# Graph convolution, skip-step LSTM and residual graph layer over 64 batches

A Trainium2 kernel in raw Bass, and a series of changes to it. Each change is traced through the code, then its result is given.

The kernel handles 64 batches in four groups of 16, each split into two streams of eight that own four PSUM banks apiece. Per group it normalises X into H0, runs two graph convolutions (U, Z, Y and the split HH/HL), runs 22 LSTM units over skips 1 to 4, adds the transposed result to X, normalises into H3, and applies a three-part adjacency layer whose output is added to X and stored. That last layer of one group is interleaved with the LSTM units of the next, in pieces placed by the STEADY and LATE plans. TensorE does the matmuls, ScalarE the activations and the U and UK copies, VectorE the statistics and most adds and splits, Pool the inverse square roots, the constants, the weight splits and the addition of BIAS to X, and the sync engine the DMAs. Counting semaphores are the only order between engines; TensorE, ScalarE and VectorE run groups 1 and 2 in `Fori` loops.

## The inputs

The reference program's inputs, by name, type and shape:

~~~text
x: float32 [64, 128, 128]
adj: float32 [128, 128]
L0_gnn_Wg0: float32 [128, 128]
L0_gnn_bg0: float32 [128]
L0_gnn_Wg1: float32 [128, 128]
L0_gnn_bg1: float32 [128]
L0_gnn_Wih: float32 [4, 512, 128]
L0_gnn_Whh: float32 [4, 512, 128]
L0_gnn_bih: float32 [4, 512]
L0_gnn_bhh: float32 [4, 512]
L1_gnn_W: float32 [3, 128, 128]
L1_gnn_bias: float32 [128]
~~~

## The kernel

This version passes the check below.

~~~python
from collections import namedtuple
from contextlib import ExitStack
import concourse.bass as bass
from concourse import mybir
F32 = mybir.dt.float32
F32R = mybir.dt.float32r
ALU = mybir.AluOpType
ACT = mybir.ActivationFunctionType
B, T, D = 64, 128, 128
G = 16
GROUPS = B // G
HB = G // 2
STREAMS = 2
PACK = 512 // T
QUARTERS = 4
HBANKS = HB // PACK
EPS = 1e-5
ADJ_PARTS = 3
I, F, C, O = range(4)
FIRST_STEP = (I, C, O)
LATER_STEP = (I, C, F, O)
F_READ = LATER_STEP.index(F) + 1
SKIPS = (1, 2, 3, 4)
def lstm_units():
    units = []
    for p in SKIPS:
        chunks = max(1, (T // p) * HB // 512)
        nw = (T // p) // chunks
        for c in range(chunks):
            for j in range(p):
                for s in range(STREAMS):
                    units.append((p, s, j, c * nw, nw, FIRST_STEP if j == 0 else LATER_STEP))
    return units
UNITS = lstm_units()
GATES_BEFORE = [sum(len(u[5]) for u in UNITS[:k]) for k in range(len(UNITS) + 1)]
GATES = GATES_BEFORE[-1]
STEPS_OF = [2 if u[5] == FIRST_STEP else 4 for u in UNITS]
STEPS_BEFORE = [sum(STEPS_OF[:k]) for k in range(len(UNITS) + 1)]
STEPS = STEPS_BEFORE[-1]
def last_unit(k, s):
    return next((n for n in range(k - 1, -1, -1) if UNITS[n][1] == s), None)
LAST_OF = [last_unit(len(UNITS), s) for s in range(STREAMS)]
ADJP, OUTP = "adj", "out"
Plan = namedtuple("Plan", [
    "at",
    "after_f",
    "chunks",
    "read_after",
    "read_ahead",
    "out_before",
])
def both(n):
    return (ADJP, n), (OUTP, n - 1)
START = {(1, 1): ((ADJP, 0),), (2, 0): both(1), (2, 1): both(2), (2, 2): both(3),
         (3, 0): both(4), (3, 1): both(5), (3, 2): both(6)}
STEADY = Plan(
    at={**START, (4, 0): both(7), (4, 1): both(8), (4, 2): both(9), (5, 0): both(10), (5, 1): ((OUTP, 10),),
        (7, 4): ((ADJP, 11),), (9, 0): both(12), (10, 1): ((OUTP, 12),),
        (13, 4): ((ADJP, 13),), (15, 0): both(14), (15, 2): both(15), (16, 1): ((OUTP, 15),)},
    after_f=(11, 13), chunks=((0, 3), (3, 3), (6, 3), (9, 2), (11, 2), (13, 3)),
    read_after={2: 0, 3: 1, 4: 2, 5: 3}, read_ahead={10: 4, 16: 5}, out_before={7: 4, 11: 5, 17: 6})
LATE = Plan(
    at={**START, (4, 0): ((OUTP, 6),), (7, 4): ((ADJP, 7),), (9, 0): both(8), (10, 1): ((OUTP, 8),),
        (13, 4): ((ADJP, 9),), (15, 0): both(10), (15, 2): both(11), (16, 1): ((OUTP, 11),)},
    after_f=(7, 9), chunks=((0, 3), (3, 3), (6, 1), (7, 2), (9, 3), (12, 4)),
    read_after={2: 0, 3: 1, 4: 2}, read_ahead={10: 3, 16: 4}, out_before={7: 3, 11: 4, 17: 5})
CHUNKS = len(STEADY.chunks)
TAIL = range(LATE.chunks[-1][0], G)
NORM_AT, SPLIT_AT = 0, 2
CELL_EARLY = (1, 2, 15)
def chunk_of(plan, n):
    c = next(c for c, (first, size) in enumerate(plan.chunks) if first <= n < first + size)
    return c, n == plan.chunks[c][0], n == sum(plan.chunks[c]) - 1
LN_STATS_AT = {4 + k: range(3 * k, min(3 * k + 3, G)) for k in range(6)}
LN_COMBINE_AT = 10
LN_APPLY_AT = {12 + k: (2 * k, 2 * k + 1) for k in range(G // 2)}
LN_RELU_AT = {15: 0, 19: 1}
def program(nc, x_tbd, adj_t, wg0, bg0_col, wg1, bg1, wih_t, whh_t, bih_t, bhh_t, w_l1, bias, out_tbd):
    with ExitStack() as ctx:
        def sb(name, shape, dt=F32):
            return ctx.enter_context(nc.sbuf_tensor(name, shape, dt))
        def sem(name):
            return ctx.enter_context(nc.semaphore(name))
        X = sb("X", [T, B, D])
        H0 = sb("H0", [T, G, D])
        H3 = sb("H3", [T, G, D])
        H3H = sb("H3H", [T, HB, D], F32R)
        H3L = sb("H3L", [T, HB, D], F32R)
        U = sb("U", [128, STREAMS, HB * T])
        Z = sb("Z", [128, STREAMS, HB * T])
        Y = sb("Y", [T, STREAMS, HB * D])
        UK = sb("UK", [128, 4, ADJ_PARTS * T])
        HH = sb("HH", [128, STREAMS, T, HB], F32R)
        HL = sb("HL", [128, STREAMS, T, HB], F32R)
        SH = sb("SH", [128, STREAMS, 512], F32R)
        SL = sb("SL", [128, STREAMS, 512], F32R)
        GT = sb("GT", [128, STREAMS, 4, 512])
        CS = sb("CS", [128, STREAMS, 512])
        IC = sb("IC", [128, STREAMS, 512])
        TC = sb("TC", [128, STREAMS, 512])
        HT = sb("HT", [128, STREAMS, 512])
        WI = sb("WI", [D, 4, 4 * D])
        WH = sb("WH", [D, 3, 4 * D])
        WIH = sb("WIH", [D, 4, 4 * D], F32R)
        WIL = sb("WIL", [D, 4, 4 * D], F32R)
        WHH = sb("WHH", [D, 3, 4 * D], F32R)
        WHL = sb("WHL", [D, 3, 4 * D], F32R)
        ADJ = sb("ADJ", [T, T])
        ADJ3 = sb("ADJ3", [T, ADJ_PARTS, T])
        ADJ3H = sb("ADJ3H", [T, ADJ_PARTS, T], F32R)
        ADJ3L = sb("ADJ3L", [T, ADJ_PARTS, T], F32R)
        WG0 = sb("WG0", [D, D])
        WG1 = sb("WG1", [D, D])
        WL1 = sb("WL1", [D, ADJ_PARTS, D])
        BG0 = sb("BG0", [D, 1])
        BG0T = sb("BG0T", [D, T])
        BG1 = sb("BG1", [T, D])
        BIAS = sb("BIAS", [T, D])
        BI = sb("BI", [D, 16])
        BH = sb("BH", [D, 16])
        BG = sb("BG", [D, 16])
        ONES = sb("ONES", [T, D])
        IDENT = sb("IDENT", [128, 128])
        IDENTR = sb("IDENTR", [128, 128], F32R)
        ST1 = sb("ST1", [T, G, 6])
        MINUS1 = sb("MINUS1", [T, G])
        SHIFT1 = sb("SHIFT1", [T, G])
        VE1 = sb("VE1", [T, G])
        RS1 = sb("RS1", [T, G])
        ST2 = sb("ST2", [T, G, 6])
        MINUS2 = sb("MINUS2", [T, G])
        SHIFT2 = sb("SHIFT2", [T, HB])
        LN = sb("LN", [T, 5, G])
        VE2 = sb("VE2", [T, G])
        RS2 = sb("RS2", [T, G])
        NHALF = sb("NHALF", [T, G])
        PS = ctx.enter_context(nc.psum_tensor("PS", [128, 8, 512], F32))
        x_quarter = [sem(f"x_quarter{q}") for q in range(QUARTERS)]
        x_rest = sem("x_rest")
        w_adj = sem("w_adj")
        w_gcn = sem("w_gcn")
        w_lstm = sem("w_lstm")
        w_late = sem("w_late")
        consts = sem("consts")
        split_w = sem("split_w")
        bias_ready = sem("bias_ready")
        rowsum_mm = sem("rowsum_mm")
        bn1 = sem("bn1")
        ln_step = sem("ln_step")
        var1 = sem("var1")
        rs1 = sem("rs1")
        shift1 = sem("shift1")
        norm1 = sem("norm1")
        h0_first = sem("h0_first")
        h0_ready = sem("h0_ready")
        u_mm = sem("u_mm")
        u_sb = sem("u_sb")
        z_mm = sem("z_mm")
        z_sb = sem("z_sb")
        h1_ready = sem("h1_ready")
        y_mm = sem("y_mm")
        y_sb = sem("y_sb")
        out_ready = sem("out_ready")
        v_mm = sem("v_mm")
        h_high = sem("h_high")
        h_low = sem("h_low")
        gate_mm = sem("gate_mm")
        gate_act = sem("gate_act")
        lstm_step = sem("lstm_step")
        cell_ready = sem("cell_ready")
        tanh_ready = sem("tanh_ready")
        h_out = sem("h_out")
        t_mm = sem("t_mm")
        x2_ready = sem("x2_ready")
        bn2 = sem("bn2")
        var2 = sem("var2")
        rs2 = sem("rs2")
        shift2 = sem("shift2")
        norm2 = sem("norm2")
        h3_first = sem("h3_first")
        h3_high = sem("h3_high")
        h3_second = sem("h3_second")
        xb_ready = sem("xb_ready")
        uk_mm = sem("uk_mm")
        uk_sb = sem("uk_sb")
        out_mm = sem("out_mm")
        stored = sem("stored")
        COMBINE = 5
        def bank(s, n):
            return PS[:, 4 * s + n, :]
        def as_batches(ap):
            return ap.rearrange("p (b t) -> p b t", b=PACK)
        def windows(h, s, p, j, w0, nw):
            first = p * w0 + j
            return h[:, s, first:first + p * (nw - 1) + 1:p, :]
        def wait_apart(eng, sem, count, met, met_count):
            count = count if isinstance(count, int) else eng.snap(count)
            eng.wait_ge(met, met_count)
            eng.wait_ge(sem, count)
        block = ctx.enter_context(nc.Block())
        @block.sync
        def _(sp):
            for q in range(QUARTERS):
                part = slice(q * G // QUARTERS, (q + 1) * G // QUARTERS)
                sp.dma_start(X[:, part, :], x_tbd[:, part, :]).then_inc(x_quarter[q], 16)
                if q == 0:
                    sp.dma_start(ADJ[:, :], adj_t).then_inc(w_adj, 16)
            sp.dma_start(WG0[:, :], wg0).then_inc(w_gcn, 16)
            sp.dma_start(BG0[:, :], bg0_col).then_inc(w_gcn, 16)
            sp.dma_start(WG1[:, :], wg1).then_inc(w_gcn, 16)
            sp.dma_start(BG1[:, :], bg1.rearrange("(a n) -> a n", a=1).broadcast_to([T, D])).then_inc(w_gcn, 16)
            sp.dma_start(BI[:, :], bih_t).then_inc(w_gcn, 16)
            sp.dma_start(BH[:, :], bhh_t).then_inc(w_gcn, 16)
            sp.dma_start(WI[:, :, :], wih_t).then_inc(w_lstm, 16)
            sp.dma_start(WH[:, :, :], whh_t).then_inc(w_lstm, 16)
            sp.dma_start(WL1[:, :, :], w_l1).then_inc(w_late, 16)
            sp.dma_start(BIAS[:, :], bias.rearrange("(a n) -> a n", a=1).broadcast_to([T, D])).then_inc(w_late, 16)
            for g in range(1, GROUPS):
                sp.dma_start(X[:, g * G:(g + 1) * G, :], x_tbd[:, g * G:(g + 1) * G, :]).then_inc(x_rest, 16)
            def store(i, plan):
                for c, (first, size) in enumerate(plan.chunks):
                    sp.wait_ge(out_ready, CHUNKS * i + c + 1)
                    part = bass.ds(i * G + first, size)
                    sp.dma_start(out_tbd[:, part, :], X[:, part, :]).then_inc(stored, 16)
            with sp.Fori(0, GROUPS - 2) as i:
                store(i, STEADY)
            store(GROUPS - 2, LATE)
            store(GROUPS - 1, STEADY)
            sp.wait_ge(stored, 16 * GROUPS * CHUNKS)
        @block.gpsimd
        def _(pool):
            pool.memset(ONES[:, :], 1.0).then_inc(consts, 1)
            pool.memset(NHALF[:, :], -0.5).then_inc(consts, 1)
            def rstd(ve, var, count, rs, done, lo, hi):
                pool.wait_ge(var, count)
                pool.tensor_tensor(rs[:, lo:hi], ve[:, lo:hi], NHALF[:, lo:hi], ALU.pow).then_inc(done, 1)
            pool.wait_ge(consts, 2)
            for q in range(QUARTERS):
                part = slice(q * G // QUARTERS, (q + 1) * G // QUARTERS)
                rstd(VE1, var1, 2 * q + 2, RS1, rs1, part.start, part.stop)
                pool.wait_ge(rs1, q + 1)
                pool.tensor_tensor(SHIFT1[:, part], MINUS1[:, part], RS1[:, part], ALU.mult).then_inc(shift1, 1)
            pool.wait_ge(w_lstm, 32)
            done = 0
            for p in range(4):
                pairs = [(WI[:, p, :], WIH[:, p, :], WIL[:, p, :])]
                if p:
                    pairs.append((WH[:, p - 1, :], WHH[:, p - 1, :], WHL[:, p - 1, :]))
                for w, high, low in pairs:
                    pool.tensor_copy(high, w).then_inc(split_w, 1)
                    done += 1
                    pool.wait_ge(split_w, done)
                    pool.tensor_tensor(low, w, high.bitcast(F32), ALU.subtract).then_inc(split_w, 1)
                    done += 1
            pool.memset(IDENT[:, :], 0.0).then_inc(consts, 1)
            pool.wait_ge(consts, 3)
            pool.affine_select(out=IDENT[:, :], in_=IDENT[:, :], compare_op=ALU.not_equal, fill=1.0,
                               base=0, pattern=[[-1, 128]], channel_multiplier=1).then_inc(consts, 1)
            pool.wait_ge(consts, 4)
            pool.tensor_copy(IDENTR[:, :], IDENT[:, :]).then_inc(consts, 1)
            pool.wait_ge(w_adj, 16)
            for k, (op, sign) in enumerate(((ALU.is_equal, 1), (ALU.is_gt, 1), (ALU.is_gt, -1))):
                pool.affine_select(out=ADJ3[:, k, :], in_=ADJ[:, :], compare_op=op, fill=0.0,
                                   base=0, pattern=[[-sign, T]], channel_multiplier=sign).then_inc(consts, 1)
            pool.wait_ge(consts, 8)
            pool.tensor_copy(ADJ3H[:, :, :], ADJ3[:, :, :]).then_inc(consts, 1)
            pool.wait_ge(consts, 9)
            pool.tensor_tensor(ADJ3L[:, :, :], ADJ3[:, :, :], ADJ3H[:, :, :].bitcast(F32),
                               ALU.subtract).then_inc(consts, 1)
            pool.wait_ge(w_late, 32)
            def group(i, more):
                if more:
                    rstd(VE1, var1, 2 * (QUARTERS + i + 1), RS1, rs1, 0, G)
                for s in range(STREAMS):
                    rstd(VE2, var2, 2 * STREAMS * i + 2 * s + 2, RS2, rs2, HB * s, HB * s + HB)
                    if s == 0:
                        pool.wait_ge(rs2, STREAMS * i + 1)
                        pool.tensor_tensor(SHIFT2[:, :], MINUS2[:, 0:HB], RS2[:, 0:HB], ALU.mult).then_inc(shift2, 1)
                for s in range(STREAMS):
                    if s == 0:
                        pool.wait_ge(h3_first, HB * i + HB)
                    else:
                        pool.wait_ge(norm2, HB * i + HB)
                    part = bass.ds(i * G + s * HB, HB)
                    pool.tensor_tensor(X[:, part, :], X[:, part, :],
                                       BIAS[:, :].unsqueeze(1).broadcast_to([T, HB, D]),
                                       ALU.add).then_inc(xb_ready, 1)
            with pool.Fori(0, GROUPS - 1) as i:
                group(i, True)
            group(GROUPS - 1, False)
        @block.tensor
        def _(pe):
            def graph_u(s, g):
                first = isinstance(g, int) and g == 0
                if not first:
                    pe.wait_ge(h0_ready, STREAMS * (g - 1) + s + 1)
                for n in range(HB):
                    if first:
                        pe.wait_ge(h0_first, HB * s + n + 1)
                    mm = pe.matmul(as_batches(bank(s, 2 + n // PACK))[:, n % PACK, :],
                                   H0[:, s * HB + n, :], ADJ[:, :], start=True, stop=True)
                    if n % PACK == PACK - 1:
                        mm.then_inc(u_mm, 1)
            def graph_z(s, g, after_transpose):
                for n in range(HBANKS):
                    pe.wait_ge(u_sb, 2 * HBANKS * g + s * HBANKS + n + 1)
                    if after_transpose:
                        pe.wait_ge(x2_ready, 2 * HBANKS * (g - 1) + s * HBANKS + n + 1)
                    pe.matmul(bank(s, n), WG0[:, :], U[:, s, 512 * n:512 * n + 512],
                              start=True, stop=True).then_inc(z_mm, 1)
            def graph_y(s, g):
                for n in range(HB):
                    if n % PACK == 0:
                        pe.wait_ge(h1_ready, 2 * HBANKS * g + s * HBANKS + n // PACK + 1)
                    mm = pe.matmul(as_batches(bank(s, 2 + n // PACK))[:, n % PACK, :],
                                   Z[:, s, T * n:T * n + T], WG1[:, :], start=True, stop=True)
                    if n % PACK == PACK - 1:
                        mm.then_inc(y_mm, 1)
            def graph_v(s, g):
                for n in range(HB):
                    if n % PACK == 0:
                        pe.wait_ge(y_sb, 2 * HBANKS * g + s * HBANKS + n // PACK + 1)
                    mm = pe.matmul(as_batches(bank(s, n // PACK))[:, n % PACK, :],
                                   Y[:, s, D * n:D * n + D], ADJ[:, :], start=True, stop=True)
                    if n % PACK == PACK - 1:
                        mm.then_inc(v_mm, 1)
            def unit(k, i, plan):
                p, s, j, w0, nw, gates = UNITS[k]
                prev = last_unit(k, s)
                n = nw * HB
                if prev is None:
                    pe.wait_ge(h_high, 2 * HBANKS * i + HBANKS * (s + 1))
                    pe.wait_ge(h_low, 2 * HBANKS * i + HBANKS * (s + 1))
                if s == 0 and j == 0 and w0 == 0 and isinstance(i, int) and i == 0:
                    pe.wait_ge(split_w, 4 * p - 2)
                if plan and k in plan.out_before:
                    pe.wait_ge(out_ready, CHUNKS * (i - 1) + plan.out_before[k])
                x_high, x_low = windows(HH, s, p, j, w0, nw), windows(HL, s, p, j, w0, nw)
                for m, q in enumerate(gates):
                    for what, b in plan.at.get((k, m), ()) if plan else ():
                        last_piece(what, b, i - 1, k, plan)
                    if j == 0 and p > 1 and m == 0:
                        pe.wait_ge(lstm_step, STEPS * i + STEPS_BEFORE[prev] + STEPS_OF[prev])
                    if prev is not None:
                        read = UNITS[prev][5].index(q) if q in UNITS[prev][5] else 0
                        pe.wait_ge(gate_act, GATES * i + GATES_BEFORE[prev] + read + 1)
                    dst = bank(s, q)[:, 0:n].rearrange("p (w b) -> p w b", b=HB)
                    cols = slice(q * D, q * D + D)
                    pe.matmul(dst, WIH[:, p - 1, cols], x_high, start=True, stop=False)
                    pe.matmul(dst, WIL[:, p - 1, cols], x_high, start=False, stop=False)
                    if j == 0 and p > 1 and m == 0:
                        pe.wait_ge(h_out, len(UNITS) * i + prev + 1)
                    mm = pe.matmul(dst, WIH[:, p - 1, cols], x_low, start=False, stop=(j == 0))
                    if j == 0:
                        mm.then_inc(gate_mm, 1)
                if j > 0:
                    pe.wait_ge(lstm_step, STEPS * i + STEPS_BEFORE[prev] + STEPS_OF[prev])
                    for q in gates:
                        dst = bank(s, q)[:, 0:n]
                        cols = slice(q * D, q * D + D)
                        pe.matmul(dst, WHH[:, p - 2, cols], SH[:, s, 0:n], start=False, stop=False)
                        pe.matmul(dst, WHL[:, p - 2, cols], SH[:, s, 0:n], start=False, stop=False)
                        if q == gates[0]:
                            pe.wait_ge(h_out, len(UNITS) * i + prev + 1)
                        pe.matmul(dst, WHH[:, p - 2, cols], SL[:, s, 0:n], start=False,
                                  stop=True).then_inc(gate_mm, 1)
                for what, b in plan.at.get((k, len(gates)), ()) if plan else ():
                    last_piece(what, b, i - 1, k, plan)
            def transpose_h(s, i):
                pe.wait_ge(lstm_step, STEPS * i + STEPS_BEFORE[LAST_OF[s] + 1])
                for n in range(HB):
                    dst = as_batches(bank(s, n // PACK))[:, n % PACK, :]
                    pe.matmul(dst, HH[:, s, :, n], IDENTR[:, :], start=True, stop=False)
                    if n == 0:
                        pe.wait_ge(h_out, len(UNITS) * i + LAST_OF[s] + 1)
                    mm = pe.matmul(dst, HL[:, s, :, n], IDENTR[:, :], start=False, stop=True)
                    if n % PACK == PACK - 1:
                        mm.then_inc(t_mm, 1)
            def last_uk(g, n, ps):
                if n < HB:
                    pe.wait_ge(h3_first, HB * g + n + 1)
                elif n == HB:
                    pe.wait_ge(h3_second, g + 1)
                dst = ps[:, 0:ADJ_PARTS * T]
                adj, adj_high, adj_low = (a[:, :, :].rearrange("p k t -> p (k t)") for a in (ADJ3, ADJ3H, ADJ3L))
                if n < HB:
                    pe.matmul(dst, H3[:, n, :], adj, start=True, stop=True).then_inc(uk_mm, 1)
                else:
                    pe.matmul(dst, H3H[:, n - HB, :], adj_high, start=True, stop=False)
                    pe.matmul(dst, H3H[:, n - HB, :], adj_low, start=False, stop=False)
                    pe.matmul(dst, H3L[:, n - HB, :], adj_high, start=False, stop=True).then_inc(uk_mm, 1)
            def last_out(g, n, ps, plan):
                c, first, last = chunk_of(plan, n)
                pe.wait_ge(uk_sb, G * g + n + 1)
                for k in range(ADJ_PARTS):
                    mm = pe.matmul(as_batches(ps)[:, n - plan.chunks[c][0], :], UK[:, n % 4, k * T:(k + 1) * T],
                                   WL1[:, k, :], start=(k == 0), stop=(k == ADJ_PARTS - 1))
                if last:
                    mm.then_inc(out_mm, 1)
            def last_piece(what, n, g, k, plan):
                c, first, last = chunk_of(plan, n)
                if what == ADJP:
                    if n in plan.after_f:
                        pe.wait_ge(gate_act, GATES * g + GATES + GATES_BEFORE[last_unit(k, 0)] + F_READ)
                    elif n:
                        pe.wait_ge(uk_sb, G * g + n)
                    last_uk(g, n, bank(0, F))
                else:
                    if n in plan.after_f:
                        pe.wait_ge(gate_act, GATES * g + GATES + GATES_BEFORE[last_unit(k, 1)] + F_READ)
                    elif first and n:
                        pe.wait_ge(out_ready, CHUNKS * g + c)
                    last_out(g, n, bank(1, F), plan)
            pe.wait_ge(w_adj, 16)
            graph_u(0, 0)
            pe.wait_ge(consts, 2)
            pe.matmul(bank(0, 0)[:, 0:T], ONES[:, :], ADJ[:, :], start=True, stop=True).then_inc(rowsum_mm, 1)
            graph_u(1, 0)
            pe.wait_ge(bias_ready, 2)
            pe.wait_ge(w_gcn, 6 * 16)
            for s in range(STREAMS):
                graph_z(s, 0, False)
            for s in range(STREAMS):
                graph_y(s, 0)
            for s in range(STREAMS):
                graph_v(s, 0)
            def units(i, plan):
                for k in range(len(UNITS)):
                    unit(k, i, plan)
            def next_graph(i):
                pe.wait_ge(gate_act, GATES * i + GATES_BEFORE[LAST_OF[0]] + len(LATER_STEP))
                graph_u(0, i + 1)
                transpose_h(0, i)
                pe.wait_ge(gate_act, GATES * i + GATES)
                graph_u(1, i + 1)
                transpose_h(1, i)
                graph_z(0, i + 1, True)
                graph_z(1, i + 1, True)
                for s in range(STREAMS):
                    graph_y(s, i + 1)
                for s in range(STREAMS):
                    graph_v(s, i + 1)
            units(0, None)
            pe.wait_ge(consts, 10)
            pe.wait_ge(w_late, 32)
            next_graph(0)
            with pe.Fori(1, GROUPS - 1) as i:
                units(i, STEADY)
                next_graph(i)
            i = GROUPS - 1
            units(i, LATE)
            ring = [bank(0, 2), bank(0, 3), bank(1, 2), bank(1, 3)]
            pe.wait_ge(gate_act, GATES * i + GATES_BEFORE[LAST_OF[0]] + len(LATER_STEP))
            last_uk(i - 1, TAIL[0], ring[0])
            transpose_h(0, i)
            last_uk(i - 1, TAIL[1], ring[1])
            pe.wait_ge(gate_act, GATES * i + GATES)
            last_uk(i - 1, TAIL[2], ring[2])
            last_out(i - 1, TAIL[0], ring[3], LATE)
            transpose_h(1, i)
            last_uk(i - 1, TAIL[3], ring[0])
            for n in TAIL[1:]:
                last_out(i - 1, n, ring[3], LATE)
            out_ring = [bank(0, 0), bank(0, 1), bank(1, 0), bank(1, 1)]
            lag = 2
            for n in range(G + lag):
                if n == 3:
                    pe.wait_ge(out_ready, CHUNKS * i)
                if n < G:
                    last_uk(i, n, ring[n % 4])
                if n >= lag:
                    c, first, last = chunk_of(STEADY, n - lag)
                    if first and c >= 4:
                        pe.wait_ge(out_ready, CHUNKS * i + c - 3)
                    last_out(i, n - lag, out_ring[c % 4], STEADY)
        @block.scalar
        def _(act):
            def relu_h0(s, g):
                act.wait_ge(norm1, G * (g - 1) + HB * (s + 1))
                part = H0[:, s * HB:(s + 1) * HB, :]
                act.activation(part, part, ACT.Relu).then_inc(h0_ready, 1)
            def copy_u(s, g):
                for n in range(HBANKS):
                    act.wait_ge(u_mm, 2 * HBANKS * g + s * HBANKS + n + 1)
                    act.activation(U[:, s, 512 * n:512 * n + 512], bank(s, 2 + n), ACT.Copy).then_inc(u_sb, 1)
            def relu_z(s, g):
                for n in range(HBANKS):
                    act.wait_ge(z_sb, 2 * HBANKS * g + s * HBANKS + n + 1)
                    part = Z[:, s, 512 * n:512 * n + 512]
                    act.activation(part, part, ACT.Relu).then_inc(h1_ready, 1)
            def high_h(s, g):
                for n in range(HBANKS):
                    act.wait_ge(v_mm, 2 * HBANKS * g + s * HBANKS + n + 1)
                    act.activation(HH[:, s, :, n * PACK:(n + 1) * PACK].rearrange("p t b -> p b t"),
                                   as_batches(bank(s, n)), ACT.Relu).then_inc(h_high, 1)
            def norm_relu_h3(i, batches):
                act.wait_ge(shift2, i + 1)
                for b in batches:
                    act.activation(H3[:, b, :], X[:, i * G + b, :], ACT.Relu,
                                   bias=SHIFT2[:, b:b + 1], scale=RS2[:, b:b + 1]).then_inc(h3_first, 1)
            def copy_uk(g, n, ps):
                act.wait_ge(uk_mm, G * g + n + 1)
                act.activation(UK[:, n % 4, :], ps[:, 0:ADJ_PARTS * T], ACT.Copy).then_inc(uk_sb, 1)
            act.wait_ge(consts, 2)
            act.activation(TC[:, 0, 0:G], NHALF[:, :], ACT.Sigmoid)
            for b in range(G):
                if b % (G // QUARTERS) == 0:
                    act.wait_ge(shift1, b // (G // QUARTERS) + 1)
                act.activation(H0[:, b, :], X[:, b, :], ACT.Relu, bias=SHIFT1[:, b:b + 1],
                               scale=RS1[:, b:b + 1]).then_inc(h0_first, 1)
            copy_u(0, 0)
            copy_u(1, 0)
            for part in (relu_z, high_h):
                part(0, 0)
                part(1, 0)
            act.wait_ge(bias_ready, 1)
            def unit(k, i, plan):
                p, s, j, w0, nw, gates = UNITS[k]
                prev = last_unit(k, s)
                n = nw * HB
                if p == 1 and prev is not None:
                    act.wait_ge(lstm_step, STEPS * i + STEPS_BEFORE[prev] + STEPS_OF[prev] - 1)
                for m, q in enumerate(gates):
                    for what, b in plan.at.get((k, m), ()) if plan else ():
                        if what == ADJP:
                            copy_uk(i - 1, b, bank(0, F))
                    act.wait_ge(gate_mm, GATES * i + GATES_BEFORE[k] + m + 1)
                    act.activation(GT[:, s, q, 0:n], bank(s, q)[:, 0:n],
                                   ACT.Tanh if q == C else ACT.Sigmoid,
                                   bias=BG[:, 4 * (p - 1) + q:4 * (p - 1) + q + 1]).then_inc(gate_act, 1)
                for what, b in plan.at.get((k, len(gates)), ()) if plan else ():
                    if what == ADJP:
                        copy_uk(i - 1, b, bank(0, F))
                if plan is LATE and k == len(UNITS) - 1:
                    copy_uk(i - 1, TAIL[0], bank(0, 2))
                act.wait_ge(cell_ready, len(UNITS) * i + k + 1)
                act.activation(TC[:, s, 0:n], CS[:, s, 0:n], ACT.Tanh).then_inc(tanh_ready, 1)
            def units(i, more, plan):
                for k in range(len(UNITS)):
                    unit(k, i, plan)
                    if more and k in LN_RELU_AT:
                        relu_h0(LN_RELU_AT[k], i + 1)
            def next_graph(i):
                for part in (copy_u, relu_z):
                    part(0, i + 1)
                    part(1, i + 1)
                norm_relu_h3(i, range(HB))
                high_h(0, i + 1)
                high_h(1, i + 1)
            units(0, True, None)
            next_graph(0)
            with act.Fori(1, GROUPS - 1) as i:
                units(i, True, STEADY)
                next_graph(i)
            i = GROUPS - 1
            units(i, False, LATE)
            ring = [bank(0, 2), bank(0, 3), bank(1, 2), bank(1, 3)]
            for n in TAIL[1:]:
                copy_uk(i - 1, n, ring[(n - TAIL[0]) % 3])
            ahead = 3
            norm_relu_h3(i, range(ahead))
            for n in range(G):
                if n + ahead < HB:
                    norm_relu_h3(i, [n + ahead])
                copy_uk(i, n, ring[n % 4])
        @block.vector
        def _(dve):
            def stats1(g, batches):
                for b in batches:
                    dve.bn_stats(ST1[:, b, :], X[:, g * G + b, :]).then_inc(bn1, 1)
            def combine(st, done, count, before, minus, ve, var, lo, hi):
                diff, total, spread, square, both = (LN[:, n, lo:hi] for n in range(5))
                dve.wait_ge(done, count)
                dve.tensor_tensor(diff, st[:, lo:hi, 1], st[:, lo:hi, 4], ALU.subtract).then_inc(ln_step, 1)
                dve.tensor_tensor(total, st[:, lo:hi, 1], st[:, lo:hi, 4], ALU.add).then_inc(ln_step, 1)
                dve.tensor_tensor(spread, st[:, lo:hi, 2], st[:, lo:hi, 5], ALU.add).then_inc(ln_step, 1)
                dve.wait_ge(ln_step, before + 1)
                dve.tensor_tensor(square, diff, diff, ALU.mult).then_inc(ln_step, 1)
                dve.wait_ge(ln_step, before + 2)
                dve.tensor_scalar(minus[:, lo:hi], total, -0.5, None, ALU.mult).then_inc(var, 1)
                dve.wait_ge(ln_step, before + 4)
                dve.scalar_tensor_tensor(out=both, in0=square, scalar=D / 4, in1=spread,
                                         op0=ALU.mult, op1=ALU.add).then_inc(ln_step, 1)
                dve.wait_ge(ln_step, before + 5)
                dve.tensor_scalar(ve[:, lo:hi], both, 1 / D, EPS, ALU.mult, ALU.add).then_inc(var, 1)
            def norm_h0(g, ready, batches):
                dve.wait_ge(rs1, ready)
                for b in batches:
                    dve.tensor_scalar(H0[:, b, :], X[:, g * G + b, :], MINUS1[:, b:b + 1], RS1[:, b:b + 1],
                                      ALU.add, ALU.mult).then_inc(norm1, 1)
            def bias_z(s, g):
                for n in range(HBANKS):
                    dve.wait_ge(z_mm, 2 * HBANKS * g + s * HBANKS + n + 1)
                    dve.tensor_tensor(as_batches(Z[:, s, 512 * n:512 * n + 512]), as_batches(bank(s, n)),
                                      BG0T[:, :].unsqueeze(1).broadcast_to([128, PACK, T]),
                                      ALU.add).then_inc(z_sb, 1)
            def bias_y(s, g):
                for n in range(HBANKS):
                    dve.wait_ge(y_mm, 2 * HBANKS * g + s * HBANKS + n + 1)
                    dve.tensor_tensor(as_batches(Y[:, s, 512 * n:512 * n + 512]), as_batches(bank(s, 2 + n)),
                                      BG1[:, :].unsqueeze(1).broadcast_to([128, PACK, D]),
                                      ALU.add).then_inc(y_sb, 1)
            def low_h(s, g):
                for n in range(HBANKS):
                    dve.wait_ge(h_high, 2 * HBANKS * g + s * HBANKS + n + 1)
                    part = slice(n * PACK, (n + 1) * PACK)
                    dve.scalar_tensor_tensor(out=HL[:, s, :, part].rearrange("p t b -> p b t"),
                                             in0=as_batches(bank(s, n)), scalar=0.0,
                                             in1=HH[:, s, :, part].rearrange("p t b -> p b t").bitcast(F32),
                                             op0=ALU.max, op1=ALU.subtract).then_inc(h_low, 1)
            def unit_cell(k, i):
                p, s, j, w0, nw, gates = UNITS[k]
                n = nw * HB
                done = GATES * i + GATES_BEFORE[k]
                steps = STEPS * i + STEPS_BEFORE[k]
                dve.wait_ge(gate_act, done + 2)
                if j == 0:
                    dve.tensor_tensor(CS[:, s, 0:n], GT[:, s, I, 0:n], GT[:, s, C, 0:n],
                                      ALU.mult).then_inc(cell_ready, 1)
                    return
                dve.tensor_tensor(IC[:, s, 0:n], GT[:, s, I, 0:n], GT[:, s, C, 0:n],
                                  ALU.mult).then_inc(lstm_step, 1)
                dve.wait_ge(gate_act, done + 3)
                dve.tensor_tensor(CS[:, s, 0:n], GT[:, s, F, 0:n], CS[:, s, 0:n],
                                  ALU.mult).then_inc(lstm_step, 1)
                dve.wait_ge(lstm_step, steps + 2)
                dve.tensor_tensor(CS[:, s, 0:n], IC[:, s, 0:n], CS[:, s, 0:n],
                                  ALU.add).then_inc(cell_ready, 1)
            def hidden_parts(k):
                p, s, j, w0, nw, gates = UNITS[k]
                n = nw * HB
                if j == p - 1:
                    return (windows(HH, s, p, j, w0, nw), windows(HL, s, p, j, w0, nw),
                            HT[:, s, 0:n].rearrange("p (w b) -> p w b", b=HB))
                return SH[:, s, 0:n], SL[:, s, 0:n], HT[:, s, 0:n]
            def unit_hidden(k, i):
                p, s, j, w0, nw, gates = UNITS[k]
                n = nw * HB
                steps = STEPS * i + STEPS_BEFORE[k] + STEPS_OF[k]
                high, low, full = hidden_parts(k)
                dve.wait_ge(tanh_ready, len(UNITS) * i + k + 1)
                dve.tensor_tensor(HT[:, s, 0:n], GT[:, s, O, 0:n], TC[:, s, 0:n],
                                  ALU.mult).then_inc(lstm_step, 1)
                dve.wait_ge(lstm_step, steps - 1)
                dve.tensor_copy(high, full).then_inc(lstm_step, 1)
            def unit_low(k, i):
                high, low, full = hidden_parts(k)
                dve.wait_ge(lstm_step, STEPS * i + STEPS_BEFORE[k] + STEPS_OF[k])
                dve.tensor_tensor(low, full, high.bitcast(F32), ALU.subtract).then_inc(h_out, 1)
            def add_x(s, i):
                for n in range(HBANKS):
                    dve.wait_ge(t_mm, 2 * HBANKS * i + s * HBANKS + n + 1)
                    part = bass.ds(i * G + s * HB + n * PACK, PACK)
                    dve.tensor_tensor(X[:, part, :], as_batches(bank(s, n)), X[:, part, :],
                                      ALU.add).then_inc(x2_ready, 1)
            def stats2(s, i):
                wait_apart(dve, x2_ready, 2 * HBANKS * i + HBANKS * (s + 1), x_quarter[0], 16)
                for b in range(s * HB, s * HB + HB):
                    dve.bn_stats(ST2[:, b, :], X[:, i * G + b, :]).then_inc(bn2, 1)
            def combine2(s, i, more):
                combine(ST2, bn2, G * i + HB * (s + 1), COMBINE * (QUARTERS + 3 * i + s + (1 if more else 0)),
                        MINUS2, VE2, var2, s * HB, s * HB + HB)
            def norm_h3(i):
                dve.wait_ge(rs2, STREAMS * i + 2)
                for b in range(HB, G):
                    dve.tensor_scalar(H3[:, b, :], X[:, i * G + b, :], MINUS2[:, b:b + 1], RS2[:, b:b + 1],
                                      ALU.add, ALU.mult).then_inc(norm2, 1)
            def split_h3(i):
                wait_apart(dve, norm2, HB * i + HB, x_quarter[0], 16)
                dve.tensor_scalar(H3H[:, :, :], H3[:, HB:G, :], 0.0, None, ALU.max).then_inc(h3_high, 1)
                wait_apart(dve, h3_high, i + 1, x_quarter[0], 16)
                dve.scalar_tensor_tensor(out=H3L[:, :, :], in0=H3[:, HB:G, :], scalar=0.0,
                                         in1=H3H[:, :, :].bitcast(F32),
                                         op0=ALU.max, op1=ALU.subtract).then_inc(h3_second, 1)
            def add_out(g, c, ps, plan):
                first, size = plan.chunks[c]
                dve.wait_ge(out_mm, CHUNKS * g + c + 1)
                dve.wait_ge(xb_ready, STREAMS * g + (first + size - 1) // HB + 1)
                part = bass.ds(g * G + first, size)
                dve.tensor_tensor(X[:, part, :], as_batches(ps)[:, 0:size, :], X[:, part, :],
                                  ALU.add).then_inc(out_ready, 1)
            for q in range(QUARTERS):
                lo, hi = q * G // QUARTERS, (q + 1) * G // QUARTERS
                dve.wait_ge(x_quarter[q], 16)
                stats1(0, range(lo, hi))
                combine(ST1, bn1, hi, COMBINE * q, MINUS1, VE1, var1, lo, hi)
            dve.wait_ge(w_gcn, 6 * 16)
            dve.tensor_tensor(BG[:, :], BI[:, :], BH[:, :], ALU.add).then_inc(bias_ready, 1)
            dve.wait_ge(rowsum_mm, 1)
            dve.tensor_scalar(BG0T[:, :], bank(0, 0)[:, 0:T], BG0[:, 0:1], None, ALU.mult).then_inc(bias_ready, 1)
            dve.wait_ge(bias_ready, 2)
            for part in (bias_z, bias_y, low_h):
                part(0, 0)
                part(1, 0)
            dve.wait_ge(x_rest, 16 * (GROUPS - 1))
            def units(i, more, plan):
                for k in range(len(UNITS)):
                    if plan and k in plan.read_ahead:
                        add_out(i - 1, plan.read_ahead[k], bank(1, F), plan)
                    if k not in CELL_EARLY:
                        unit_cell(k, i)
                    if plan and k in plan.read_after:
                        add_out(i - 1, plan.read_after[k], bank(1, F), plan)
                    if more and k in LN_STATS_AT:
                        stats1(i + 1, LN_STATS_AT[k])
                    if more and k == LN_COMBINE_AT:
                        combine(ST1, bn1, G * i + 2 * G, COMBINE * (QUARTERS + 3 * i),
                                MINUS1, VE1, var1, 0, G)
                    if more and k in LN_APPLY_AT:
                        norm_h0(i + 1, QUARTERS + i + 1, LN_APPLY_AT[k])
                    unit_hidden(k, i)
                    if k + 1 in CELL_EARLY:
                        unit_cell(k + 1, i)
                    unit_low(k, i)
                    if plan and k == NORM_AT:
                        norm_h3(i - 1)
                    if plan and k == SPLIT_AT:
                        split_h3(i - 1)
            def next_graph(i):
                add_x(0, i)
                stats2(0, i)
                add_x(1, i)
                bias_z(0, i + 1)
                combine2(0, i, True)
                bias_z(1, i + 1)
                bias_y(0, i + 1)
                bias_y(1, i + 1)
                stats2(1, i)
                low_h(0, i + 1)
                combine2(1, i, True)
                low_h(1, i + 1)
            units(0, True, None)
            next_graph(0)
            with dve.Fori(1, GROUPS - 1) as i:
                units(i, True, STEADY)
                next_graph(i)
            i = GROUPS - 1
            units(i, False, LATE)
            add_x(0, i)
            stats2(0, i)
            combine2(0, i, False)
            add_x(1, i)
            stats2(1, i)
            combine2(1, i, False)
            add_out(i - 1, CHUNKS - 1, bank(1, 3), LATE)
            norm_h3(i)
            split_h3(i)
            out_ring = [bank(0, 0), bank(0, 1), bank(1, 0), bank(1, 1)]
            for c in range(CHUNKS):
                add_out(i, c, out_ring[c % 4], STEADY)
def kernel(**inputs):
    import numpy as np
    import concourse.bacc as bacc
    from concourse import mybir as _mybir
    from concourse.bass_utils import run_bass_kernel_spmd
    a = {k: np.asarray(v) for k, v in inputs.items()}
    def gates_t(w):
        return w.transpose(2, 0, 1)
    laid_out = {
        "x_tbd": a["x"].transpose(1, 0, 2),
        "adj_t": a["adj"].T,
        "wg0": a["L0_gnn_Wg0"],
        "bg0_col": a["L0_gnn_bg0"].reshape(D, 1),
        "wg1": a["L0_gnn_Wg1"],
        "bg1": a["L0_gnn_bg1"],
        "wih_t": gates_t(a["L0_gnn_Wih"]),
        "whh_t": gates_t(a["L0_gnn_Whh"][1:]),
        "bih_t": a["L0_gnn_bih"].reshape(16, D).T,
        "bhh_t": a["L0_gnn_bhh"].reshape(16, D).T,
        "w_l1": a["L1_gnn_W"].transpose(1, 0, 2),
        "bias": a["L1_gnn_bias"],
    }
    nc = bacc.Bacc("TRN2", target_bir_lowering=False, num_devices=1)
    arrays, args = {}, []
    for name, v in laid_out.items():
        v = np.ascontiguousarray(v)
        arrays[name] = v
        args.append(nc.dram_tensor(name, v.shape, _mybir.dt.from_np(v.dtype), kind="ExternalInput").ap())
    args.append(nc.dram_tensor("out_tbd", (T, B, D), _mybir.dt.float32, kind="ExternalOutput").ap())
    program(nc, *args)
    r = run_bass_kernel_spmd(nc, [arrays], core_ids=[0])
    return np.ascontiguousarray(r.results[0]["out_tbd"].transpose(1, 0, 2))
~~~

## The check

Each version is built for the chip and then run in the instruction-level simulator with its race detector on. The run must end, and the outputs must be finite and agree with the reference within bounds. A version can fail by a data race (a PSUM bank conflict among them), a semaphore race, a deadlock, NaN or inf, wrong values, a read of memory that it has not written, or a refusal by the build. The simulator fills memory that was never written with NaN and refuses most reads of bytes that still belong to an earlier tile.

## Change 1, to the kernel above

~~~diff
--- before.py
+++ after.py
@@ -116,6 +116,9 @@
         BG0T = sb("BG0T", [D, T])
         BG1 = sb("BG1", [T, D])
         BIAS = sb("BIAS", [T, D])
+        BIASH = sb("BIASH", [T, D], F32R)
+        BIAS2 = sb("BIAS2", [T, D], F32R)
+        TWO = sb("TWO", [T, T], F32R)
         BI = sb("BI", [D, 16])
         BH = sb("BH", [D, 16])
         BG = sb("BG", [D, 16])
@@ -180,7 +183,7 @@
         h3_first = sem("h3_first")
         h3_high = sem("h3_high")
         h3_second = sem("h3_second")
-        xb_ready = sem("xb_ready")
+        bias_parts = sem("bias_parts")
         uk_mm = sem("uk_mm")
         uk_sb = sem("uk_sb")
         out_mm = sem("out_mm")
@@ -268,6 +271,13 @@
             pool.tensor_tensor(ADJ3L[:, :, :], ADJ3[:, :, :], ADJ3H[:, :, :].bitcast(F32),
                                ALU.subtract).then_inc(consts, 1)
             pool.wait_ge(w_late, 32)
+            pool.memset(TWO[:, :].bitcast(F32), 0.0).then_inc(bias_parts, 1)
+            pool.tensor_copy(BIASH[:, :], BIAS[:, :]).then_inc(bias_parts, 1)
+            pool.wait_ge(bias_parts, 2)
+            pool.memset(TWO[0:2, :].bitcast(F32), 1.0).then_inc(bias_parts, 1)
+            pool.tensor_tensor(BIAS2[:, :], BIAS[:, :], BIASH[:, :].bitcast(F32), ALU.subtract).then_inc(bias_parts, 1)
+            pool.wait_ge(bias_parts, 4)
+            pool.tensor_copy(BIAS2[0:1, :], BIASH[0:1, :].bitcast(F32)).then_inc(bias_parts, 1)
             def group(i, more):
                 if more:
                     rstd(VE1, var1, 2 * (QUARTERS + i + 1), RS1, rs1, 0, G)
@@ -276,15 +286,6 @@
                     if s == 0:
                         pool.wait_ge(rs2, STREAMS * i + 1)
                         pool.tensor_tensor(SHIFT2[:, :], MINUS2[:, 0:HB], RS2[:, 0:HB], ALU.mult).then_inc(shift2, 1)
-                for s in range(STREAMS):
-                    if s == 0:
-                        pool.wait_ge(h3_first, HB * i + HB)
-                    else:
-                        pool.wait_ge(norm2, HB * i + HB)
-                    part = bass.ds(i * G + s * HB, HB)
-                    pool.tensor_tensor(X[:, part, :], X[:, part, :],
-                                       BIAS[:, :].unsqueeze(1).broadcast_to([T, HB, D]),
-                                       ALU.add).then_inc(xb_ready, 1)
             with pool.Fori(0, GROUPS - 1) as i:
                 group(i, True)
             group(GROUPS - 1, False)
@@ -391,10 +392,15 @@
                     pe.matmul(dst, H3L[:, n - HB, :], adj_high, start=False, stop=True).then_inc(uk_mm, 1)
             def last_out(g, n, ps, plan):
                 c, first, last = chunk_of(plan, n)
+                if first:
+                    size = plan.chunks[c][1]
+                    pe.matmul(as_batches(ps)[:, 0:size, :], TWO[:, :],
+                              BIAS2[:, :].unsqueeze(1).broadcast_to([T, size, D]), start=True, stop=False,
+                              skip_group_check=True)
                 pe.wait_ge(uk_sb, G * g + n + 1)
                 for k in range(ADJ_PARTS):
                     mm = pe.matmul(as_batches(ps)[:, n - plan.chunks[c][0], :], UK[:, n % 4, k * T:(k + 1) * T],
-                                   WL1[:, k, :], start=(k == 0), stop=(k == ADJ_PARTS - 1))
+                                   WL1[:, k, :], start=False, stop=(k == ADJ_PARTS - 1), skip_group_check=True)
                 if last:
                     mm.then_inc(out_mm, 1)
             def last_piece(what, n, g, k, plan):
@@ -443,6 +449,7 @@
             units(0, None)
             pe.wait_ge(consts, 10)
             pe.wait_ge(w_late, 32)
+            pe.wait_ge(bias_parts, 5)
             next_graph(0)
             with pe.Fori(1, GROUPS - 1) as i:
                 units(i, STEADY)
@@ -675,7 +682,6 @@
             def add_out(g, c, ps, plan):
                 first, size = plan.chunks[c]
                 dve.wait_ge(out_mm, CHUNKS * g + c + 1)
-                dve.wait_ge(xb_ready, STREAMS * g + (first + size - 1) // HB + 1)
                 part = bass.ds(g * G + first, size)
                 dve.tensor_tensor(X[:, part, :], as_batches(ps)[:, 0:size, :], X[:, part, :],
                                   ALU.add).then_inc(out_ready, 1)
~~~

The Pool additions of BIAS to X and their xb_ready are removed, and last_out now opens each chunk with a TWO by BIAS2 matmul onto which the UK products accumulate. Two things are to be checked: whether each opening matmul reaches its bank only after that bank's earlier reader has finished, and whether add_out's writes to X and Pool's rewrites of SHIFT2 and RS2 follow norm_relu_h3's reads.

`last_out` issues the opening matmul ahead of `pe.wait_ge(uk_sb, G * g + n + 1)`, so only earlier waits guard its bank. In `bank(1, F)`, chunk 0 opens in unit 2, after unit 1 waited for `h_high` and `h_low` 4i+4, past both readers. Later chunks wait for `out_ready` 6g+c in `last_piece`; those in `after_f` get that count from `out_before`, plus the gate's `gate_act`. LATE chunk 5 takes `bank(1, 3)` after `gate_act` GATES*i+GATES. In `out_ring`, `h3_first` descends from `add_x(0, i)` through `shift2`, and `h3_second`, waited at n = 8 where chunk 2 opens, from `add_x(1, i)`; chunks 4 and 5 wait on `out_ready`. Every earlier reader has finished.

For n < 8 `last_uk` waits for `h3_first` HB*g+n+1, then `uk_mm`, `uk_sb` and `out_mm` follow, and `add_out` waits on `out_mm`: ACT has read those batches. Batches 8 to 15 are read by DVE's own `norm_h3`. Pool's next RS2 write waits for `var2` 4(i+1)+2, raised by DVE after `add_out` of chunk 4, hence after `h3_first` 8i+8; SHIFT2 follows RS2.

Verdict: it passes the check.

Result: the version passed the check.

## Change 2, on top of change 1

~~~diff
--- before.py
+++ after.py
@@ -449,7 +449,6 @@
             units(0, None)
             pe.wait_ge(consts, 10)
             pe.wait_ge(w_late, 32)
-            pe.wait_ge(bias_parts, 5)
             next_graph(0)
             with pe.Fori(1, GROUPS - 1) as i:
                 units(i, STEADY)
~~~

The TensorE wait for bias_parts to reach 5, placed ahead of next_graph(0), is removed. Two things are to be checked: whether every path to the first last_out matmul on TWO and BIAS2 passes a wait that follows Pool's writes of them, such as one through rs1 or shift2, and whether a later Pool increment on that path implies that the final copy into BIAS2[0:1, :] has completed.

`last_out` is called from `last_piece`, which needs a plan, and from the tail. `units(0, None)` has no plan, so the first call lies in `units(1, STEADY)`, behind `next_graph(0)`. There `graph_u(0, 1)` waits for `h0_ready` 1, which `relu_h0(0, 1)` raises after `norm1` reaches 8, and DVE's `norm_h0` first waits for `rs1` 5. Four of those increments come from the quarters loop; the fifth comes from the first `rstd` in `group(0)`, issued after the copy into `BIAS2[0:1, :]`. Every path to `last_out` passes it.

`pool.wait_ge(bias_parts, 4)` has both memsets, BIASH and the subtraction finished before that copy, which leaves the copy alone to account for. The fifth `rs1` instruction writes all 128 partitions of RS1, so all eight Q7 cores share it. The Trainium skill's GPSIMD Engine Reference states that a core starts its share of the next instruction once it has finished its share of the present one, and that completion needs all eight cores. Row 0 belongs to core 0, so the fifth increment implies that the copy is complete.

Verdict: it passes the check.

Result: the version passed the check.

## Change 3, to the kernel above

~~~diff
--- before.py
+++ after.py
@@ -114,6 +114,8 @@
         WL1 = sb("WL1", [D, ADJ_PARTS, D])
         BG0 = sb("BG0", [D, 1])
         BG0T = sb("BG0T", [D, T])
+        FLOOR0 = sb("FLOOR0", [D, T])
+        YBIAS = sb("YBIAS", [T, D])
         BG1 = sb("BG1", [T, D])
         BIAS = sb("BIAS", [T, D])
         BI = sb("BI", [D, 16])
@@ -145,6 +147,7 @@
         split_w = sem("split_w")
         bias_ready = sem("bias_ready")
         rowsum_mm = sem("rowsum_mm")
+        ybias_mm = sem("ybias_mm")
         bn1 = sem("bn1")
         ln_step = sem("ln_step")
         var1 = sem("var1")
@@ -157,7 +160,6 @@
         u_sb = sem("u_sb")
         z_mm = sem("z_mm")
         z_sb = sem("z_sb")
-        h1_ready = sem("h1_ready")
         y_mm = sem("y_mm")
         y_sb = sem("y_sb")
         out_ready = sem("out_ready")
@@ -311,7 +313,7 @@
             def graph_y(s, g):
                 for n in range(HB):
                     if n % PACK == 0:
-                        pe.wait_ge(h1_ready, 2 * HBANKS * g + s * HBANKS + n // PACK + 1)
+                        pe.wait_ge(z_sb, 2 * HBANKS * g + s * HBANKS + n // PACK + 1)
                     mm = pe.matmul(as_batches(bank(s, 2 + n // PACK))[:, n % PACK, :],
                                    Z[:, s, T * n:T * n + T], WG1[:, :], start=True, stop=True)
                     if n % PACK == PACK - 1:
@@ -418,8 +420,11 @@
             graph_u(1, 0)
             pe.wait_ge(bias_ready, 2)
             pe.wait_ge(w_gcn, 6 * 16)
-            for s in range(STREAMS):
-                graph_z(s, 0, False)
+            pe.matmul(bank(1, 0)[:, 0:D], BG0T[:, :], WG1[:, :], start=True, stop=True).then_inc(ybias_mm, 1)
+            pe.wait_ge(bias_ready, 3)
+            graph_z(0, 0, False)
+            pe.wait_ge(bias_ready, 4)
+            graph_z(1, 0, False)
             for s in range(STREAMS):
                 graph_y(s, 0)
             for s in range(STREAMS):
@@ -483,11 +488,6 @@
                 for n in range(HBANKS):
                     act.wait_ge(u_mm, 2 * HBANKS * g + s * HBANKS + n + 1)
                     act.activation(U[:, s, 512 * n:512 * n + 512], bank(s, 2 + n), ACT.Copy).then_inc(u_sb, 1)
-            def relu_z(s, g):
-                for n in range(HBANKS):
-                    act.wait_ge(z_sb, 2 * HBANKS * g + s * HBANKS + n + 1)
-                    part = Z[:, s, 512 * n:512 * n + 512]
-                    act.activation(part, part, ACT.Relu).then_inc(h1_ready, 1)
             def high_h(s, g):
                 for n in range(HBANKS):
                     act.wait_ge(v_mm, 2 * HBANKS * g + s * HBANKS + n + 1)
@@ -510,9 +510,8 @@
                                scale=RS1[:, b:b + 1]).then_inc(h0_first, 1)
             copy_u(0, 0)
             copy_u(1, 0)
-            for part in (relu_z, high_h):
-                part(0, 0)
-                part(1, 0)
+            high_h(0, 0)
+            high_h(1, 0)
             act.wait_ge(bias_ready, 1)
             def unit(k, i, plan):
                 p, s, j, w0, nw, gates = UNITS[k]
@@ -541,9 +540,8 @@
                     if more and k in LN_RELU_AT:
                         relu_h0(LN_RELU_AT[k], i + 1)
             def next_graph(i):
-                for part in (copy_u, relu_z):
-                    part(0, i + 1)
-                    part(1, i + 1)
+                copy_u(0, i + 1)
+                copy_u(1, i + 1)
                 norm_relu_h3(i, range(HB))
                 high_h(0, i + 1)
                 high_h(1, i + 1)
@@ -592,13 +590,13 @@
                 for n in range(HBANKS):
                     dve.wait_ge(z_mm, 2 * HBANKS * g + s * HBANKS + n + 1)
                     dve.tensor_tensor(as_batches(Z[:, s, 512 * n:512 * n + 512]), as_batches(bank(s, n)),
-                                      BG0T[:, :].unsqueeze(1).broadcast_to([128, PACK, T]),
-                                      ALU.add).then_inc(z_sb, 1)
+                                      FLOOR0[:, :].unsqueeze(1).broadcast_to([128, PACK, T]),
+                                      ALU.max).then_inc(z_sb, 1)
             def bias_y(s, g):
                 for n in range(HBANKS):
                     dve.wait_ge(y_mm, 2 * HBANKS * g + s * HBANKS + n + 1)
                     dve.tensor_tensor(as_batches(Y[:, s, 512 * n:512 * n + 512]), as_batches(bank(s, 2 + n)),
-                                      BG1[:, :].unsqueeze(1).broadcast_to([128, PACK, D]),
+                                      YBIAS[:, :].unsqueeze(1).broadcast_to([128, PACK, D]),
                                       ALU.add).then_inc(y_sb, 1)
             def low_h(s, g):
                 for n in range(HBANKS):
@@ -688,7 +686,11 @@
             dve.tensor_tensor(BG[:, :], BI[:, :], BH[:, :], ALU.add).then_inc(bias_ready, 1)
             dve.wait_ge(rowsum_mm, 1)
             dve.tensor_scalar(BG0T[:, :], bank(0, 0)[:, 0:T], BG0[:, 0:1], None, ALU.mult).then_inc(bias_ready, 1)
-            dve.wait_ge(bias_ready, 2)
+            dve.tensor_scalar(FLOOR0[:, :], bank(0, 0)[:, 0:T], BG0[:, 0:1], -1.0,
+                              ALU.mult, ALU.mult).then_inc(bias_ready, 1)
+            dve.wait_ge(ybias_mm, 1)
+            dve.tensor_tensor(YBIAS[:, :], bank(1, 0)[:, 0:D], BG1[:, :], ALU.add).then_inc(bias_ready, 1)
+            dve.wait_ge(bias_ready, 4)
             for part in (bias_z, bias_y, low_h):
                 part(0, 0)
                 part(1, 0)
~~~

The bias and Relu on Z become a max with FLOOR0, with the remaining bias term folded into YBIAS by one start-up matmul, and relu_z and h1_ready are removed. Two things are to be checked: whether bias_ready and ybias_mm order every use of bank(0, 0) and bank(1, 0) before graph_z overwrites them, and whether max with FLOOR0 followed by YBIAS equals the former Y.

DVE raises `bias_ready` four times: BG, BG0T, FLOOR0, YBIAS. BG0T and FLOOR0 read `bank(0, 0)`; YBIAS reads `bank(1, 0)` after `dve.wait_ge(ybias_mm, 1)`. TensorE waits for 2 before its matmul on BG0T, which writes `bank(1, 0)`, a different bank from the one FLOOR0 may still be reading. It waits for 3 before `graph_z(0, 0, False)` overwrites `bank(0, 0)`, and for 4 before `graph_z(1, 0, False)` overwrites `bank(1, 0)`. The VectorE queue is strict FIFO, so counts 3 and 4 mean FLOOR0 and YBIAS are done. Every use of both banks is ordered.

Write b for BG0T. FLOOR0 takes the same row sums times BG0 times -1.0, so it is -b, and max(z, -b) equals relu(z + b) - b. `graph_y` multiplies its transpose by WG1, leaving a term -bᵀ·WG1. The start-up matmul yields bᵀ·WG1, YBIAS is that plus BG1, and the sum is the former Y up to rounding. DVE's `bias_ready` 4 wait puts both constants before `bias_z`, and `graph_y` waits on `z_sb`, raised by the sole writer of Z.

Verdict: it passes the check.

Result: the version passed the check.
